# A change to a kernel

A Trainium2 kernel in raw Bass. Each change is traced through the code before it is run; then its result is given, and at the end why.

## The inputs

From the reference program:

~~~python
kernel_name = 'mk_prb_d2_jaxref_r8_f9c1cd'
~~~

The reference program's inputs, by name, type and shape:

~~~text
L0_attn_x: float32 [32, 256, 128]
L0_attn_Wq: float32 [128, 128]
L0_attn_bq: float32 [128]
L0_attn_Wdown: float32 [128, 32]
L0_attn_bdown: float32 [32]
L0_attn_Wup: float32 [32, 256]
L0_attn_bup: float32 [256]
L0_attn_Wout: float32 [128, 128]
L0_attn_bout: float32 [128]
L0_ffn_W_gate: float32 [128, 8]
L0_ffn_W_in: float32 [8, 128, 512]
L0_ffn_b_in: float32 [8, 512]
L0_ffn_W_out: float32 [8, 512, 128]
L0_ffn_b_out: float32 [8, 128]
L1_attn_W_in: float32 [128, 384]
L1_attn_b_in: float32 [384]
L1_attn_k0: float32 [1, 128, 128]
L1_attn_k1: float32 [1, 128, 128]
L1_attn_gamma: float32 [128]
L1_attn_beta: float32 [128]
L1_attn_W_out: float32 [128, 128]
L1_attn_b_out: float32 [128]
L1_ffn_gate_w: float32 [8, 128]
L1_ffn_w1: float32 [8, 128, 512]
L1_ffn_b1: float32 [8, 512]
L1_ffn_w2: float32 [8, 512, 128]
L1_ffn_b2: float32 [8, 128]
~~~

## The kernel

This version passes the check below. Parts that the changes do not touch are left out, as marked.

~~~python
import concourse.bass as bass
from concourse import mybir
from contextlib import ExitStack
P = 128
BATCH, TIME, D = 32, 256, 128
BLKS = TIME // P
NT = BATCH * BLKS
H, DH = 16, 8
LAT = 32
E, HID = 8, 512
MK = HID // P
FT = 256
FR = FT // P
NF = 2 * NT * P // FT + E - 1
NF1 = NT + E // 2
NFL = 2 * NF1
DR = D + 2
FILL = 8
NFILL = -(-NF * FT // (FILL * P))
# ... lines 20 to 24 left out
C_ID, C_TRI, C_R8, C_THR, C_IOTA = 0, P, 2 * P, 2 * P + E, 2 * P + E + 2 * NT * P // FT
C_END = C_IOTA + NFL + 2
NTHR = 2 * NT * P // FT
# ... lines 28 to 30 left out
WCAT = HID + MK * D + MK
NPAIR = NT // 2
NG = NT // 4
OWN = 11
H_DVE = 5
T_FIRST = 10
QKV_APART = T_FIRST + 2
HEADS_APART = T_FIRST - 3
def tiles_of(b):
    f0, f1 = (7 * (b - T_FIRST + i) // 2 for i in range(2))
    return [f for f in range(max(f0, 0), min(f1, NF))]
def qkv_at(b):
    return () if b < T_FIRST else (1, 2) if b == T_FIRST else (0, 1)
# ... lines 44 to 49 stand in the diff
R_FROM = 40
LAST_STEP = max(NPAIR + 3, T_FIRST + 2 * NF // 7)
def mixed_layers(nc, x, consts, w128, w32, rows, moe0, bout0, moe1, bout1, kpad0, kpad1, out):
    fp32, bf16, i32, u32 = mybir.dt.float32, mybir.dt.bfloat16, mybir.dt.int32, mybir.dt.uint32
    ALU, ACT, AX = mybir.AluOpType, mybir.ActivationFunctionType, mybir.AxisListType
    ds = bass.ds
    ctx = ExitStack()
    with ctx:
        def sb(name, shape, dt=fp32):
            return ctx.enter_context(nc.sbuf_tensor(name, shape, dt))
        def sem(name):
            return ctx.enter_context(nc.semaphore(name))
# ... lines 62 to 64 left out
        y_d = [dram(f"y_tok{n}", (2 * TOKS + FILL * P, D)) for n in range(2)]
        xt_d = dram("xt_d", (NG, P, 4 * P))
        bo3_d = [dram(f"bo3_{n}", (3, E * D), bf16) for n in range(2)]
        b3_d = dram("b3_d", (3, B_END), bf16)
        res_d = dram("res_d", (P, NT * D))
        X = sb("X", [P, NT, D])
        XN = sb("XN", [P, NT, DR])
        BG = sb("BG", [P, 16384])
        FF = sb("FF", [P, 8736])
# ... lines 74 to 79 stand in the diff
        wqkv = sb("wqkv", [P, 3 * D])
        b3 = sb("b3", [P, B_END], bf16)
        ones3 = sb("ones3", [P, P], bf16)
        bo = sb("bo", [P, 4, P], bf16)
        xg = sb("xg", [P, 2, 4 * P])
        xT = sb("xT", [P, 2, 4 * P])
        stats = sb("stats", [P, NT, 6])
        mean = sb("mean", [P, NT])
        rawv = sb("rawv", [P, NT])
        rstd = sb("rstd", [P, 2, NT])
        shift = sb("shift", [P, 2, NT])
        var = sb("var", [P, 2, NT])
        sdev = sb("sdev", [P, 2, NT])
        tmp = sb("tmp", [P, 2, NT])
        wt = sb("wt", [P, 2, NT])
        small = sb("small", [P, 6, E])
        best = sb("best", [P, 6, NT])
        idx = sb("idx", [P, 2, NT], u32)
        eid = sb("eid", [P, NFL], i32)
        yidx = sb("yidx", [P, 4, FR], u32)
        tags = sb("tags", [P, 2, NT], u32)
# ... lines 101 to 108 left out
        S = BG[:, 13312:14336].rearrange("p (s n) -> p s n", s=2)
# ... lines 110 to 124 left out
        inf = BG[0:1, 10432:10816]
        inr = BG[0:1, 10816:11200]
        in3 = BG[0:1, 11200:11776].bitcast(bf16).rearrange("p (i n) -> p i n", i=3)
        V = BG[:, 0:8192]
        X1 = BG[:, 8192:16384]
        R = V.rearrange("p (j d) -> p j d", d=D)
        WX = X1.rearrange("p (e n) -> p e n", e=E)
        X2 = X[:, :, :].rearrange("p j d -> p (j d)")
        Vj = V.rearrange("p (d j) -> p j d", j=NT)
# ... lines 134 to 142 stand in the diff
        hT = FF[:, 5664:7712].rearrange("p (s m n) -> p s m n", s=2, m=MK)
        ys = FF[:, 7712:8736].rearrange("p (s n) -> p s n", s=4)
        Y0f = FF[:, 0:8192].rearrange("p (s c n) -> p s c n", s=4, c=8)
        HT = FF[:, 0:8192].rearrange("p (g n) -> p g n", g=NG)
        rws = TPB[0:1, 0:R_END]
        qkv = TPB[:, 0:3072].rearrange("p (s t n) -> p s t n", s=4, t=2)
        pat = TPB[:, 3072:3072 + FILL * DR]
        rts = [[a[:, i * 512:(i + 1) * 512].rearrange("p (j e) -> p j e", e=E) for i in range(7)] for a in (FF, TPB)]
# ... lines 151 to 157 stand in the diff
        psC = [psQ, psA]
        psS = [psH[2], psH[3]]
        psO = [psH[2], psH[3], psQ, psA]
        psV = [psT, psY, psH[0], psH[1]]
        psP = psA
        s_x = [sem(f"x_loaded{i}") for i in range(4)]
        s_cst = sem("weights_loaded")
        s_w3 = sem("kv_weights_loaded")
        s_set = sem("setup_done")
# ... lines 167 to 194 left out
        s_rank = sem("route_counts_in")
        s_rows = sem("row_indices_ready")
        s_route = sem("routed")
        s_sc = [sem("early_rows_scattered"), sem("late_rows_scattered")]
        s_w = [sem(f"expert_tile_loaded{i}") for i in range(4)]
        s_xs = [sem(f"rows_loaded{i}") for i in range(4)]
        s_XT = sem("rows_transposed")
        s_xsT = sem("xsT_ready")
        s_H = sem("hidden_psum")
# ... lines 204 to 212 stand in the diff
        s_xp = [sem(f"xp_loaded{i}") for i in range(4)]
        s_qps = sem("qkv_psum")
        s_qkv = sem("qkv_ready")
        s_pp = sem("pool_product_halves")
        s_own = sem("vector_products_ready")
        s_S = sem("scores_psum")
        s_sub = sem("scores_ready")
        s_exp = sem("probs_ready")
        s_pv = sem("values_weighted")
# ... lines 222 to 226 left out
        s_comb = sem("combined")
        s_resst = sem("x1_stored")
        s_resld = sem("x1_loaded")
        s_hg = sem("gate_rows_of_scalar")
        s_hd = sem("gate_rows_of_vector")
        s_xnr = sem("layer1_rows_ready")
        s_xnl = sem("late_layer1_rows_ready")
        s_rev = sem("reversed_times_ready")
        s_pps = sem("projection_psum")
# ... lines 236 to 242 stand in the diff
        s_ctr = sem("conv_transposed")
        s_cT = sem("convT_ready")
        s_ops = sem("conv_out_psum")
        s_oev = sem("conv_out_added")
        s_out = sem("out_stored")
        block = ctx.enter_context(nc.Block())
        x_v = x.rearrange("b (k p) d -> p k b d", p=P)
        out_v = out.rearrange("b (k p) d -> p k b d", p=P)
        sx_v = [sorted_x[0][0:NF * FT, :].rearrange("(f p r) d -> f p r d", p=P, r=FR),
                sorted_x[1][0:NF1 * FT, :].rearrange("(f r p) d -> f p r d", p=P, r=FR)]
        fill_v = [t.rearrange("(c p r) d -> c p (r d)", p=P, r=FILL) for t in sorted_x]
        y_v = [t[0:2 * TOKS, :].rearrange("(p n) d -> p (n d)", p=P) for t in y_d]
        moe, bout_d, kpad = [moe0, moe1], [bout0, bout1], [kpad0, kpad1]
        YW = 8 * 2 * D
        def by_dve(g):
            return g % 4 == 3 or g % 4 == 1 and g < NG // 2
        def gate_rows(g):
            return (xg, xT)[g % 2][:, (g // 2) % 2, :]
        def outputs(layer, i):
# ... lines 262 to 270 stand in the diff
            return psH[(2 * G + half) % 3]
        def heads_bank(b):
            return psQ if b < HEADS_APART else psH[3]
        def wait(eng, s, n):
            if n > 0:
                eng.wait_ge(s, n)
        def qk_product(eng, b, t, h0=0, n=H):
            q = qkv[:, b % 4, t, h0 * DH:(h0 + n) * DH].rearrange("p (h e) -> p h e", h=n)
            k = qkv[:, b % 4, t, D:2 * D].rearrange("p (g e) -> p g e", g=H)
            o = t * 2048 + h0 * D
            return eng.tensor_tensor(
                prod[:, b % 2, o:o + n * D].rearrange("p (h g e) -> p h g e", h=n, g=H),
                q[:, :, None, :].to_broadcast([P, n, H, DH]), k[:, None, :, :].to_broadcast([P, n, H, DH]), ALU.mult)
        @block.sync
        def _(sp):
# ... lines 286 to 291 left out
            def load_xp(m):
                wait(sp, s_qps, 2 * (m - 4) + 2)
                sp.dma_start(xp[:, m % 4, :], xt_pairs[m // 2, m % 2, :, :]).then_inc(s_xp[m % 4], 16)
            sp.wait_ge(s_pat, 1)
            for c in range(NFILL - NG):
                fill(0, c)
            for g in range(NG):
                sp.wait_ge(s_xt, g + 1)
                sp.dma_start(xt_d[g, :, :], xT0[:, g % 8, :]).then_inc(s_xtst[g % 8], 16)
                fill(0, NFILL - NG + g)
# ... lines 302 to 306 left out
            for s in range(8):
                sp.wait_ge(s_xtst[s], 16 * (NG // 8))
# ... lines 309 to 312 left out
            def load_weights(f):
                e = sp.value_load(eid[0:1, f:f + 1], min_val=0, max_val=E - 1)
                sp.dma_start(wc[:, f % 4, :], moe[0][ds(e, 1), :, :].rearrange("a p n -> p (a n)"))\
                    .then_inc(s_w[f % 4], 16)
                sp.dma_start(bo[0:3, f % 4, :], bo3_d[0][:, ds(e * D, D)]).then_inc(s_w[f % 4], 16)
# ... lines 318 to 329 left out
            def expert_weights(e):
                sp.wait_ge(s_cev, 16)
                sp.dma_start(WX[:, e, :], moe[1][e, :, 0:1024]).then_inc(s_wx, 16)
# ... lines 333 to 337 left out
            def load_outputs(layer):
# ... lines 339 to 341 left out
                for i in range(8):
                    if layer == 0 and i == 4:
                        sp.wait_ge(s_sub, NPAIR)
                    if layer == 1 and i == 0:
                        sp.wait_ge(s_wd, NF1)
                    wait(sp, s_comb, 8 + i - 3 if layer == 1 and i >= 4 else 0)
# ... lines 348 to 359 left out
                    load_xp(b + 4)
                for f in tiles_of(b):
                    if f + 4 < NF:
                        tile_ahead(f + 4)
            load_outputs(0)
            for i in range(8):
                sp.wait_ge(s_comb, i + 1)
                sp.dma_start(res_d[:, i * 1024:(i + 1) * 1024], X2[:, i * 1024:(i + 1) * 1024]).then_inc(s_resst, 16)
# ... lines 368 to 386 stand in the diff
                load_rows(1, f)
                if f == R_FROM:
                    sp.wait_ge(s_resst, 16 * 8)
                    sp.wait_ge(s_cg, NG)
                if R_FROM <= f < R_FROM + 8:
                    i = f - R_FROM
                    sp.dma_start(V[:, i * 1024:(i + 1) * 1024], res_d[:, i * 1024:(i + 1) * 1024]).then_inc(s_resld, 16)
            load_outputs(1)
# ... lines 395 to 400 left out
        def _(pool):
# ... lines 402 to 410 left out
            def split(dst, src, left):
                plink(pool.tensor_copy(dst[:, 0, :], src))
                plink(pool.tensor_tensor(left, src, dst[:, 0, :], ALU.subtract))
# ... lines 414 to 424 left out
            for layer in range(2):
                pool.dma_start(bo3_d[layer].rearrange("i (e d) -> e i d", e=E), bias3[:, :, (1 + layer) * D:(2 + layer) * D])\
# ... lines 427 to 429 left out
            for c0, c1 in ((0, B_IN1), (B_O1, B_END)):
                pool.dma_start(b3[0:3, c0:c1], b3_d[:, c0:c1]).then_inc(s_b3, 16)
            pool.wait_ge(s_inf, 1)
            split(in3, inf, inr)
            pool.dma_start(b3_d[:, B_IN1:B_O1].rearrange("(a i) n -> a i n", a=1), in3).then_inc(s_b3xst, 16)
            pool.wait_ge(s_b3xst, 16)
            pool.dma_start(b3[0:3, B_IN1:B_O1], b3_d[:, B_IN1:B_O1]).then_inc(s_b3x, 16)
            def beside_tensor_engine(layer, n):
                if layer == 0:
                    if n >= 14 and n % 6 == 2:
                        b, half = divmod((n - 14) // 6, 2)
                        if half:
# ... lines 442 to 452 stand in the diff
                    pool.wait_ge(s_xnr, ROWS_PARTS)
                for k in range(2):
                    pool.wait_ge(s_rows, 2 * layer + k + 1)
                    for part, (j0, j1) in enumerate(((0, TAGS_EARLY), (TAGS_EARLY, NT))):
                        wait(pool, s_sc[part], 16 * (j1 - j0) * (2 * layer + k))
                        pool.tensor_copy(XN[:, j0:j1, D + 1], wt[:, k, j0:j1])
                        plink(pool.tensor_copy(XN[:, j0:j1, D].bitcast(u32), tags[:, k, j0:j1]))
                        if layer == 1 and part == 1:
                            pool.wait_ge(s_xnl, 1)
                        for j in range(j0, j1):
                            beside_tensor_engine(layer, k * NT + j)
                            pool.indirect_dma_start(
                                sorted_x[layer], bass.IndirectOffsetOnAxis(ap=idx[:, k, j:j + 1], axis=0),
                                XN[:, j, :], None).then_inc(s_sc[part], 16)
            def scatter_outputs(layer, f):
                G = TILES[layer] + f
                pool.wait_ge(s_yev, G + 1)
                for r in range(FR):
                    pool.indirect_dma_start(
                        y_d[layer], bass.IndirectOffsetOnAxis(ap=yidx[:, G % 4, r:r + 1], axis=0),
                        ys[:, G % 4, r * D:(r + 1) * D], None).then_inc(s_ysc[G % 4], 16)
# ... lines 474 to 485 left out
            for i in range(ADD_POOL):
# ... lines 487 to 489 left out
                plink(pool.tensor_tensor(xv, xv, y[:, :, D:2 * D], ALU.add))
                pool.tensor_tensor(xv, xv, y[:, :, 0:D], ALU.add).then_inc(s_comb, 1)
            for q in range(3):
                pool.wait_ge(s_shift, q + 1)
                for j in range(16 * q, 16 * q + 16):
                    t = pool.tensor_scalar(XN[:, j, 0:D], X[:, j, :], rstd[:, 0, j:j + 1], shift[:, 0, j:j + 1],
                                           ALU.mult, ALU.add)
                t.then_inc(s_xnr, 1)
            scatter(1)
            for f in range(NF1):
                scatter_outputs(1, f)
        @block.scalar
        def _(act):
# ... lines 503 to 507 left out
            for layer in range(2):
                act.dma_start(biasf[:, (1 + layer) * D:(2 + layer) * D], bout_d[layer]).then_inc(s_bf, 16)
            def copy_xT(layer, g):
                G = layer * NG + g
                act.wait_ge(s_tr, G + 1)
                if layer == 0:
                    wait(act, s_gate, G - 7)
                    wait(act, s_xtst[g % 8], 16 * (g // 8))
# ... lines 516 to 521 left out
            def rows_T(G):
                act.wait_ge(s_XT, G + 1)
                wait(act, s_H, 2 * (G - 2) + 2)
                act.copy(xsT[:, G % 2, :], psT[:, 0:FT]).then_inc(s_xsT, 1)
            def gelus(layer, f):
                G = TILES[layer] + f
                wait(act, s_Y, G - 1)
                for m in range(MK):
                    if m % 2 == 0:
                        act.wait_ge(s_H, 2 * G + 1 + m // 2)
                    bank, c0, b0 = hidden_bank(G, m // 2), (m % 2) * FT, HID + MK * D + m
                    if layer == 0:
                        g = act.activation(hT[:, G % 2, m, :], bank[:, c0:c0 + FT], ACT.Gelu,
                                           bias=wc[:, G % 4, b0:b0 + 1])
                    else:
                        for r in range(FR):
                            g = act.activation(hT[:, G % 2, m, r * P:(r + 1) * P], bank[:, c0 + r * P:c0 + (r + 1) * P],
                                               ACT.Gelu, bias=block_weights(f, r)[:, b0:b0 + 1])
                g.then_inc(s_gelu, 1)
            def expert_evac(G):
                act.wait_ge(s_Y, G + 1)
                wait(act, s_ysc[G % 4], 32 * (G // 4))
                act.copy(yidx[:, G % 4, :], xs[:, G % 4, :, D].bitcast(u32))
                for r in range(FR):
                    t = act.activation(ys[:, G % 4, r * D:(r + 1) * D], psY[:, r * D:(r + 1) * D], ACT.Copy,
                                       scale=xs[:, G % 4, r, D + 1:D + 2])
                t.then_inc(s_yev, 1)
            def evac_qkv(m, t):
                bank = qkv_bank(m, t)
                act.wait_ge(s_qps, 2 * m + t + 1)
                if t == 0:
                    wait(act, s_pv, m - 3)
                if m < OWN:
                    if t == 0:
                        wait(act, s_own, m - 1)
                    for dst, c in ((psH[m % 2][:, t * D:(t + 1) * D], 0), (qkv[:, m % 4, t, D:2 * D], D)):
                        act.copy(dst.rearrange("p (e h) -> p e h", e=DH),
                                 bank[:, c:c + D].rearrange("p (h e) -> p e h", e=DH))
                    act.copy(qkv[:, m % 4, t, 2 * D:3 * D], bank[:, 2 * D:3 * D]).then_inc(s_qkv, 1)
                else:
                    act.copy(qkv[:, m % 4, t, :], bank[:, 0:3 * D]).then_inc(s_qkv, 1)
            def pair_heads(b):
                act.wait_ge(s_ot, b + 1)
                wait(act, s_ao, b)
# ... lines 566 to 570 left out
            def pair_exp(b):
                act.wait_ge(s_sub, b + 1)
                wait(act, s_pv, b)
# ... lines 574 to 582 left out
            for g in range(12, NG):
# ... lines 584 to 592 left out
            for b in range(LAST_STEP + 1):
                tiles = tiles_of(b)
                if b == T_FIRST:
                    rows_T(0)
                    rows_T(1)
                for c in range(max(len(tiles), 3)):
# ... lines 599 to 608 left out
                    if c < len(tiles) and tiles[c] + 2 < NF:
                        rows_T(tiles[c] + 2)
# ... lines 611 to 620 left out
            for q in range(4):
                act.wait_ge(s_shift, q + 1)
                for g in range(4 * q, 4 * q + 4):
                    if not by_dve(g):
                        wait(act, s_tr, NG + g - 3 if g >= 4 else 0)
# ... lines 626 to 633 left out
            def reverse(g):
                act.copy(xT[:, g % 2, :].rearrange("p (k n) -> p k n", k=4),
                         HT[:, g, :].rearrange("p (k n) -> p k n", k=4)[:, :, ::-1]).then_inc(s_rev, 1)
            act.wait_ge(s_xt, 2 * NG)
# ... lines 638 to 643 left out
            for u in range(NT // 2):
# ... lines 645 to 647 left out
                act.wait_ge(s_pps, u + 1)
                act.copy(VX1j[:, 2 * u:2 * u + 2, :], psV[u % 4][:, :].rearrange("p (j n) -> p j n", j=2))\
                    .then_inc(s_pev, 1)
                if u % 2 == 1 and u // 2 + 2 < NG:
# ... lines 652 to 657 left out
            for f in range(NF1):
                gelus(1, f)
            def out_T(g):
                act.wait_ge(s_ctr, g + 1)
                wait(act, s_ops, g - 1)
                act.copy(xT[:, g % 2, :], psH[g % 2][:, :]).then_inc(s_cT, 1)
            for g in range(NG):
                out_T(g)
        @block.tensor
        def _(pe):
# ... lines 668 to 673 left out
            for c0, w in key_value(w3s[:, P:P + 2 * D]):
                t = pe.matmul(psT[:, c0:c0 + D], w3s[:, 0:P], w, start=True, stop=True)
            t.then_inc(s_wps, 1)
            one = ones[0:1, :]
            for (c0, w), (_, r) in zip(key_value(w3s[:, P:P + 2 * D]), key_value(rws[:, D:3 * D])):
                pe.matmul(psY[:, c0:c0 + D], one, r, start=True, stop=False)
                t = pe.matmul(psY[:, c0:c0 + D], bdn[:, :], w, start=False, stop=True)
# ... lines 681 to 684 left out
            def transposes_and_gates(layer, wg):
# ... lines 686 to 690 left out
                def gates(g):
                    pe.wait_ge(s_xt, NG * layer + g + 1)
                    if layer == 0 and g == 12:
                        pe.wait_ge(s_inf, 1)
                    for k in range(4):
                        j = 4 * g + k
                        bank, c0 = (psQ, j * E) if j < 48 else (psA, (j - 48) * E)
                        n = min(P, 512 - c0)
                        src = xT0[:, g % 8, :] if layer == 0 else HT[:, g, :]
                        t = pe.matmul(bank[:, c0:c0 + n], src[:, k * P:(k + 1) * P],
                                      w1s[:, wg:wg + n], start=True, stop=True)
                    t.then_inc(s_gate, 1)
                for g in range(NG):
                    if layer == 0:
                        bank = psH[g % 2]
                        pe.wait_ge(s_xn, g + 1)
                        wait(pe, s_xt, g - 1)
                    else:
                        bank = psH[g % 4]
                        made = len([n for n in range(g + 1) if by_dve(n) == by_dve(g)])
                        pe.wait_ge(s_hd if by_dve(g) else s_hg, made)
                        wait(pe, s_xt, NG + g - 3 if g >= 4 else 0)
                    for k in range(4):
                        src = XN[:, 4 * g + k, 0:D] if layer == 0 else gate_rows(g)[:, k * D:(k + 1) * D]
                        t = pe.transpose(bank[:, k * P:(k + 1) * P], src, ident)
# ... lines 716 to 718 left out
                gates(NG - 1)
# ... lines 720 to 723 left out
            def rows_X(layer, f):
                G = TILES[layer] + f
                pe.wait_ge(s_xs[G % 4], 16 * (G // 4 + 1))
                wait(pe, s_xsT, G)
                for r in range(FR):
                    t = pe.transpose(psT[:, r * P:(r + 1) * P], xs[:, G % 4, r, 0:D], ident)
                t.then_inc(s_XT, 1)
            def hidden(layer, f):
                G = TILES[layer] + f
                if layer == 0:
                    pe.wait_ge(s_w[f % 4], 32 * (f // 4 + 1))
                else:
                    pe.wait_ge(s_wd, f + 1)
                pe.wait_ge(s_xsT, G + 1)
                wait(pe, s_gelu, G - 1)
                if G < 2:
                    pe.wait_ge((s_own, s_sub)[G], OWN)
                for m in range(MK):
                    if m == MK // 2:
                        wait(pe, s_gelu, G)
                    bank, c0 = hidden_bank(G, m // 2), (m % 2) * FT
                    if layer == 0:
                        t = pe.matmul(bank[:, c0:c0 + FT], wc[:, G % 4, m * P:(m + 1) * P], xsT[:, G % 2, :],
                                      start=True, stop=True)
                    else:
                        for r in range(FR):
                            t = pe.matmul(bank[:, c0 + r * P:c0 + (r + 1) * P], block_weights(f, r)[:, m * P:(m + 1) * P],
                                          xsT[:, G % 2, r * P:(r + 1) * P], start=True, stop=True)
                    if m % 2 == 1:
                        t.then_inc(s_H, 1)
            def expert_out(layer, f):
# ... lines 755 to 768 stand in the diff
                wait(pe, s_xup, b)
                if b == HEADS_APART:
                    pe.wait_ge(s_sub, OWN - 1)
                for t in range(2):
                    i = pe.transpose(heads_bank(b)[:, t * P:(t + 1) * P], On[:, b % 3, t * P:(t + 1) * P], ident)
                i.then_inc(s_ot, 1)
            def heads_out(b):
                pe.wait_ge(s_otsb, b + 1)
                pe.matmul(heads_bank(b)[:, 0:256].rearrange("p (t d) -> p t d", t=2), ones3[:, :],
                          b3[:, None, B_O0:B_O0 + D].to_broadcast([P, 2, D]), start=True, stop=False)
# ... lines 779 to 784 left out
            def sum_products(b):
                pe.wait_ge(s_own, b + 1)
                wait(pe, s_sub, b - 1)
# ... lines 788 to 792 left out
            def qkv_tile(m, t):
                bank = qkv_bank(m, t)
                if t == 0:
                    pe.wait_ge(s_xp[m % 4], 16 * (m // 4 + 1))
                if m < QKV_APART:
                    wait(pe, s_qkv, 2 * m - 1 + t)
# ... lines 799 to 802 left out
                pe.matmul(bank[:, 0:3 * D], ones3[:, :], b3[:, B_QKV:B_QKV + 3 * D], start=True, stop=False)
                pe.matmul(bank[:, 0:3 * D], xp[:, m % 4, t * P:(t + 1) * P], wqkv[:, :], start=False, stop=True)\
# ... lines 805 to 814 left out
            for b in range(LAST_STEP + 1):
# ... lines 816 to 819 left out
                for c in range(max(len(tiles), 3)):
# ... lines 821 to 824 left out
                    if c < len(tiles):
                        hidden(0, tiles[c])
# ... lines 827 to 840 left out
            def project(u):
                wait(pe, s_pev, u - 3)
                pe.wait_ge(s_rev, u // 2 + 1)
                bank = psV[u % 4]
                pe.matmul(bank[:, :].rearrange("p (j n) -> p j n", j=2), ones3[:, :],
                          b3[:, None, B_IN1:B_IN1 + 2 * D].to_broadcast([P, 2, 2 * D]), start=True, stop=False)
                for k in range(2):
                    c0 = (2 * (u % 2) + k) * P
                    for q, rows in ((0, HT[:, u // 2, c0:c0 + P]), (1, xT[:, (u // 2) % 2, c0:c0 + P])):
                        c = (2 * k + q) * D
                        t = pe.matmul(bank[:, c:c + D], rows, w1s[:, W_IN1 + q * D:W_IN1 + (q + 1) * D],
                                      start=False, stop=(k == 1 and q == 1))
                t.then_inc(s_pps, 1)
            def project_gate2(g):
                wait(pe, s_gev, g - 1)
                bank = psH[2 + g % 2]
                pe.matmul(bank[:, :].rearrange("p (k d) -> p k d", k=4), ones3[:, :],
                          b3[:, None, B_IN1 + 2 * D:B_IN1 + 3 * D].to_broadcast([P, 4, D]), start=True, stop=False)
                for k in range(4):
                    t = pe.matmul(bank[:, k * P:(k + 1) * P], HT[:, g, k * P:(k + 1) * P],
# ... lines 861 to 864 left out
            for u in range(NT // 2):
                if u == COUNTS_AT:
                    route_counts(1)
                project(u)
                if u >= NT // 2 - NG + 2:
                    project_gate2(u - (NT // 2 - NG + 2))
            for g in range(NG - 2, NG):
                project_gate2(g)
            pe.wait_ge(s_pev, NT // 2)
            def convolution(cv):
# ... lines 875 to 889 stand in the diff
            convolution(0)
            pe.wait_ge(s_cev, 16)
            convolution(1)
            rows_X(1, 0)
            for f in range(NF1):
                if f + 1 < NF1:
                    rows_X(1, f + 1)
                hidden(1, f)
                if f > 0:
                    expert_out(1, f - 1)
            expert_out(1, NF1 - 1)
            def out_tiles_T(g):
                pe.wait_ge(s_cg, g + 1)
                wait(pe, s_cT, g - 1)
                for k in range(4):
                    t = pe.transpose(psH[g % 2][:, k * P:(k + 1) * P], X[:, 4 * g + k, :], ident)
                t.then_inc(s_ctr, 1)
            def out_project(g):
                pe.wait_ge(s_cT, g + 1)
                wait(pe, s_oev, g - 3)
                bank = psO[g % 4]
                pe.matmul(bank[:, :].rearrange("p (k d) -> p k d", k=4), ones3[:, :],
                          b3[:, None, B_O1:B_O1 + D].to_broadcast([P, 4, D]), start=True, stop=False)
                for k in range(4):
                    t = pe.matmul(bank[:, k * P:(k + 1) * P], xT[:, g % 2, k * P:(k + 1) * P],
# ... lines 915 to 917 left out
            for g in range(NG):
                if g + 1 < NG:
# ... lines 920 to 922 left out
        def _(dve):
# ... lines 924 to 930 left out
            def stats_of(src, j0, j1, loads=False):
                for j in range(j0, j1):
                    if loads and j % 16 == 0:
                        dve.wait_ge(s_x[j // 16], 16)
                    t = dve.bn_stats(stats[:, j, :], src[:, j, :])
                link(t)
            def variance(j0, j1, norms):
                me, qe, mo, qo = (stats[:, j0:j1, i] for i in (1, 2, 4, 5))
                mn, rv, tm = mean[:, j0:j1], rawv[:, j0:j1], tmp[:, 0, j0:j1]
                dve.tensor_tensor(mn, me, mo, ALU.add)
                dve.tensor_tensor(rv, qe, qo, ALU.add)
                link(dve.tensor_tensor(tm, me, mo, ALU.subtract))
                link(dve.scalar_tensor_tensor(out=tm, in0=tm, scalar=0.25, in1=tm, op0=ALU.mult, op1=ALU.mult))
                link(dve.scalar_tensor_tensor(out=rv, in0=rv, scalar=1.0 / D, in1=tm, op0=ALU.mult, op1=ALU.add))
                t = dve.tensor_scalar(var[:, 0, j0:j1], rv, 1.0, EPS, ALU.mult, ALU.add)
                if norms == 2:
                    t = dve.tensor_scalar(var[:, 1, j0:j1], rv, 1.0 + EPS, EPS * EPS, ALU.mult, ALU.add)
                t.then_inc(s_var, 1)
            def inverse_root(n, j0, j1, norms):
# ... lines 950 to 955 left out
                link(dve.scalar_tensor_tensor(out=r, in0=t, scalar=1.5, in1=r, op0=ALU.add, op1=ALU.mult))
                return dve.scalar_tensor_tensor(
                    out=shift[:, 0:norms, j0:j1], in0=mean[:, None, j0:j1].to_broadcast([P, norms, j1 - j0]), scalar=-0.5,
                    in1=r, op0=ALU.mult, op1=ALU.mult)
            def norm_rows(j):
                return dve.tensor_scalar(XN[:, j, 0:D], X[:, j, :], rstd[:, 0, j:j + 1], shift[:, 0, j:j + 1],
                                         ALU.mult, ALU.add)
# ... lines 963 to 969 left out
            def bt(ap, n):
                return ap[:, :, None].to_broadcast([P, NT, n])
            def be(ap):
                return ap[:, None, :].to_broadcast([P, NT, E])
            def route_scores():
                dve.wait_ge(s_gate, NG)
# ... lines 976 to 980 left out
            def choose(j0, j1):
# ... lines 982 to 985 left out
                ranks = rank8[:, None, :].to_broadcast([P, n, E])
                def bn(ap):
                    return ap[:, :, None].to_broadcast([P, n, E])
                dve.wait_ge(s_gate, NG + j1 // 4)
# ... lines 990 to 994 left out
                for v, c, oh in ((v1, c1, oh1), (v2, c2, oh2)):
# ... lines 996 to 1001 left out
                    if oh is oh1:
                        link(dve.scalar_tensor_tensor(out=L, in0=oh, scalar=-BIG, in1=L, op0=ALU.mult, op1=ALU.add))
# ... lines 1004 to 1006 left out
                link(dve.tensor_tensor(Mk, oh1, oh2, ALU.add))
            def route_best(layer, n):
# ... lines 1009 to 1015 left out
                if n == 0:
                    link(dve.scalar_tensor_tensor(out=rt_L, in0=oh, scalar=-BIG, in1=rt_L, op0=ALU.mult, op1=ALU.add))
            def route_weights(layer):
                if layer == 0:
                    dve.wait_ge(s_ex, 1)
                    link(dve.tensor_scalar(tb, ta, 1.0, None, ALU.add))
                    link(dve.reciprocal(wt[:, 0, :], tb))
                    link(dve.tensor_tensor(wt[:, 1, :], ta, wt[:, 0, :], ALU.mult))
                else:
                    dve.wait_ge(s_ex, 3)
                    link(dve.tensor_reduce(m1, rts[1][6], AX.X, ALU.add))
                    link(dve.scalar_tensor_tensor(out=m1, in0=m1, scalar=1e-9, in1=ta, op0=ALU.mult, op1=ALU.add))
                    link(dve.tensor_scalar(m1, m1, 1.0, None, ALU.add))
                    link(dve.reciprocal(wt[:, 0, :], m1))
                    link(dve.tensor_tensor(wt[:, 1, :], ta, wt[:, 0, :], ALU.mult))
            def route_ranks(layer):
                _, oh1, oh2, _, Mk, C, _ = rts[layer]
                if layer == 0:
                    link(dve.tensor_tensor(ta, m2, m1, ALU.subtract))
                    dve.sem_inc(s_rin, 1)
                    link(dve.tensor_tensor(Mk, oh1, oh2, ALU.add))
                for e in range(E):
                    sc = dve.tensor_tensor_scan(C[:, :, e], ones[:, 0:NT], Mk[:, :, e], 0.0, ALU.mult, ALU.add)
                link(sc)
                dve.tensor_copy(small[:, 0, :], C[:, NT - 1, :]).then_inc(s_rank, 1)
            def route_offsets(layer):
# ... lines 1042 to 1044 left out
                n, rows = ((NTHR // 2, FT), (NTHR, P))[layer]
                cmp = rcmp[:, 0:E * n].rearrange("p (e q) -> p e q", e=E)
                link(dve.scalar_tensor_tensor(out=cmp, in0=tot[:, :, None].to_broadcast([P, E, n]), scalar=float(FT // rows),
                                              in1=thr[:, None, 0:n].to_broadcast([P, E, n]), op0=ALU.mult, op1=ALU.is_gt))
                link(dve.tensor_reduce(nt, cmp, AX.X, ALU.add))
                link(dve.tensor_tensor_scan(end, ones[:, 0:E], nt, 0.0, ALU.mult, ALU.add))
                link(dve.tensor_tensor(off, end, nt, ALU.subtract))
                link(dve.tensor_scalar(off, off, float(rows), -1.0, ALU.mult, ALU.add))
                link(dve.tensor_tensor(off, off, base, ALU.add))
                link(dve.tensor_tensor(C, C, be(off), ALU.add))
            def route_rows(layer):
                rt_L, oh1, oh2, t0, _, C, _ = rts[layer]
                n = (NF, NFL)[layer]
                for k, oh in ((0, oh1), (1, oh2)):
                    link(dve.tensor_tensor(t0, C, oh, ALU.mult))
                    link(dve.tensor_reduce(ta, t0, AX.X, ALU.add))
# ... lines 1061 to 1063 left out
                link(dve.tensor_tensor(ecmp, iota[:, 0:n, None].to_broadcast([P, n, E]),
                                       end[:, None, :].to_broadcast([P, n, E]), ALU.is_ge))
                ef = rt_L.rearrange("p j e -> p (j e)")[:, 0:n]
                link(dve.tensor_reduce(ef, ecmp, AX.X, ALU.add))
                dve.tensor_scalar(eid[:, 0:n], ef, float(E - 1), None, ALU.min).then_inc(s_route, 1)
            def own_product(b):
                dve.wait_ge(s_qkv, 2 * b + 2)
                n = DH // 2
                for t in range(2):
                    for e0 in (0, n):
# ... lines 1074 to 1076 left out
                        i = dve.tensor_tensor(
                            prod[:, b % 2, o:o + n * H * H].rearrange("p (e h g) -> p e h g", e=n, h=H),
                            q[:, :, :, None].to_broadcast([P, n, H, H]), k[:, :, None, :].to_broadcast([P, n, H, H]),
# ... lines 1080 to 1082 left out
            def scores(b):
# ... lines 1084 to 1087 left out
                else:
                    dve.wait_ge(s_pp, 2 * (b - OWN) + 2)
                    dve.wait_ge(s_v, mine[b])
                    link(dve.tensor_reduce(S[:, b % 2, :], prod[:, b % 2, :].rearrange("p (n d) -> p n d", d=DH),
                                           AX.X, ALU.add))
# ... lines 1093 to 1098 left out
                wait(dve, s_sub, b)
                link(dve.tensor_reduce(Mx, raw, AX.X, ALU.max))
                dve.tensor_tensor(S3, raw, Mx[:, :, None].to_broadcast([P, 2 * H, H]), ALU.subtract).then_inc(s_sub, 1)
            def weighted(b):
                dve.wait_ge(s_exp, b + 1)
                summed = mark(dve.tensor_reduce(Sm, psP[:, :].rearrange("p (n g) -> p n g", g=H), AX.X, ALU.add))
                for t in range(2):
                    v = qkv[:, b % 4, t, 2 * D:3 * D].rearrange("p (e g) -> p e g", e=DH)
                    for h0 in (0, H // 2):
                        n, o, so = H // 2, t * 2048 + h0 * D, t * 256 + h0 * H
                        i = dve.tensor_tensor(
                            prodv[:, o:o + n * D].rearrange("p (h e g) -> p h e g", h=n, e=DH),
                            psP[:, so:so + n * H].rearrange("p (h g) -> p h g", h=n)[:, :, None, :]
                            .to_broadcast([P, n, DH, H]),
                            v[:, None, :, :].to_broadcast([P, n, DH, H]), ALU.mult)
# ... lines 1114 to 1117 left out
                reduced = mark(dve.tensor_reduce(O, prodv.rearrange("p (n g) -> p n g", g=H), AX.X, ALU.add))
# ... lines 1119 to 1121 left out
            def by_sums(b):
                dve.wait_ge(s_v, divided[b])
                wait(dve, s_ot, b - 2)
                dve.tensor_tensor(On[:, b % 3, :].rearrange("p (n e) -> p n e", e=DH), O.rearrange("p (n e) -> p n e", e=DH),
                                  Rc[:, :, None].to_broadcast([P, 2 * H, DH]), ALU.mult).then_inc(s_on, 1)
            def combine(layer, dst, i):
# ... lines 1128 to 1130 left out
                link(dve.tensor_tensor(dv, dv, y[:, :, D:2 * D], ALU.add))
                dve.tensor_tensor(dv, dv, y[:, :, 0:D], ALU.add).then_inc(s_comb, 1)
# ... lines 1133 to 1135 left out
            for a in (bo[:, :, :], ones3[:, :]):
                i = dve.memset(a, 0.0)
            link(i)
            dve.memset(ones3[0:3, :], 1.0).then_inc(s_b3set, 1)
            dve.wait_ge(s_w3, 16)
            dve.tensor_copy(bdn[:, :], w3s[:, P + 2 * D:P + 2 * D + 1].to_broadcast([LAT, P])).then_inc(s_set, 1)
# ... lines 1142 to 1151 left out
            dve.tensor_copy(kvf, psY[0:1, 0:2 * D]).then_inc(s_kv, 1)
# ... lines 1153 to 1168 left out
            for s in range(8):
                dve.wait_ge(s_xtst[s], 16 * (NG // 8))
# ... lines 1171 to 1180 left out
            for q in range(4):
# ... lines 1182 to 1191 left out
                for g in (4 * q + 1, 4 * q + 3):
                    if by_dve(g):
                        wait(dve, s_tr, NG + g - 3 if g >= 4 else 0)
                        for k in range(4):
                            j = 4 * g + k
                            t = dve.tensor_scalar(gate_rows(g)[:, k * D:(k + 1) * D], X[:, j, :], rstd[:, 1, j:j + 1],
                                                  shift[:, 1, j:j + 1], ALU.mult, ALU.add)
# ... lines 1199 to 1203 left out
            choose(TAGS_EARLY, NT)
            route_ranks(1)
            route_weights(1)
            route_offsets(1)
            route_rows(1)
            for j in range(TAGS_EARLY, NT):
                t = norm_rows(j)
            t.then_inc(s_xnl, 1)
            dve.wait_ge(s_xnr, ROWS_PARTS)
# ... lines 1213 to 1219 stand in the diff
                    .then_inc(s_gev, 1)
            def conv_gate(cv, n, gate):
                dve.wait_ge(s_cmm, 16 * cv + n + 1)
                sl = slice(512 * n, 512 * n + 512)
                dve.tensor_tensor(V[:, sl], psC[n % 2][:, :], gate[:, sl], ALU.mult).then_inc(s_cev, 1)
            dve.wait_ge(s_pev, NT // 2)
            dve.wait_ge(s_gev, NG)
            for n in range(D // 8):
                conv_gate(0, n, X1)
# ... lines 1229 to 1247 stand in the diff
                dve.wait_ge(s_H, 2 * (G - 2) + 2)
                dve.tensor_copy(xsT[:, G % 2, :], psT[:, 0:FT]).then_inc(s_xsT, 1)
            def expert_evac(f):
                G = NF + f
# ... lines 1252 to 1267 stand in the diff
                if f + 2 < NF1:
                    rows_T(f + 2)
                if f + 3 < NF1:
# ... lines 1271 to 1278 stand in the diff
                    rv = R[:, 8 * i:8 * i + 8, :]
                    t = dve.tensor_tensor(rv, rv, XN[:, 8 * i:8 * i + 8, 0:D], ALU.add)
            link(t)
            expert_evac(NF1 - 1)
            def block_out(g):
                dve.wait_ge(s_ops, g + 1)
                rv = R[:, 4 * g:4 * g + 4, :].rearrange("p a d -> p (a d)")
                dve.tensor_tensor(rv, rv, psO[g % 4][:, :], ALU.add).then_inc(s_oev, 1)
            for g in range(4):
                block_out(g)
            for i in range(8):
                dve.wait_ge(s_oev, 2 * i + 2)
                combine(1, R, i)
                for g in (2 * i + 4, 2 * i + 5):
                    if g < NG:
                        block_out(g)
def kernel(**inputs):
# ... lines 1296 to 1300 left out
    consts = _np.concatenate([
        _np.eye(P), _np.triu(_np.ones((P, P)), 1), _np.tile(_np.arange(E, 0, -1), (P, 1)),
        _np.tile(FT * _np.arange(NTHR), (P, 1)), _np.tile(_np.arange(NFL), (P, 1)),
        -1.0 * (_np.arange(P)[:, None] >= [[1, 2]])], 1).astype(_np.float32)
    def experts(w_in, b_in, w_out):
        return _np.concatenate([w_in, w_out.reshape(E, MK, P, D).transpose(0, 2, 1, 3).reshape(E, P, MK * D),
                                b_in.reshape(E, MK, P).transpose(0, 2, 1)], 2)
# ... lines 1308 to 1332 left out
~~~

## The check

Each version is built for the chip and then run in the instruction-level simulator with its race detector on. The run must end, and the outputs must be finite and agree with the reference within bounds. A version can fail by a data race, a semaphore race, a deadlock, NaN or inf, wrong values, a read of memory that it has not written, or a refusal by the build. The simulator fills memory that was never written with NaN and refuses most reads of bytes that still belong to an earlier tile. The race detector takes semaphore waits and drains, with what follows from them, as order. Queue order serves between TensorE's matmuls and transposes, except in the row-tile case below; on another engine it does not order a compute instruction's write after an earlier compute instruction's read, whatever the distance. It also counts as data races, when nothing orders them, two engines on one PSUM bank and 32-partition quadrant, reads included; two matmuls from different row tiles of one tiling mode into one bank and quadrant; and two Pool instructions in which different Q7 cores both read or both write the same 16 partitions, the cores being counted from each operand's start partition. A wait on an engine's compute instruction covers its earlier compute instructions. Most reads of SBUF or PSUM bytes last written under another tensor's name are refused, padding included.

## Change 1, to the kernel above

~~~diff
--- before.py
+++ after.py
@@ -44,6 +44,7 @@
 FIRST = tuple((j, j + 16) for j in range(0, NT, 16))
 ROWS_PARTS = 3
 TAGS_EARLY = 48
+TPS = 5
 ADD_POOL = 6
 COUNTS_AT = 5
 TILES = (0, NF, NF + NF1)
@@ -74,6 +75,7 @@
         TPB = sb("TPB", [P, 3072 + FILL * DR])
         cst = sb("cst", [P, C_END])
         w1s = sb("w1s", [P, W_END])
+        bix = sb("bix", [P, E, MK])
         w3s = sb("w3s", [LAT, LAT + 2 * D + P - LAT + 1])
         ones = sb("ones", [P, P])
         bdn = sb("bdn", [LAT, P])
@@ -134,9 +136,8 @@
         VX1j = BG[:, :].rearrange("p (d j) -> p j d", j=NT)
         X2j = X2.rearrange("p (d j) -> p j d", j=NT)
         wb = [a[:, i * 1028:(i + 1) * 1028] for a in (FF, TPB) for i in range(4)]
-        box = xg[:, 0, :].bitcast(bf16).rearrange("p (e n) -> p e n", e=E)
-        bix = xg[:, 1, 0:E * MK].rearrange("p (e m) -> p e m", e=E)
-        bot = xg[:, 1, 2 * E * MK:2 * E * MK + 256].bitcast(bf16).rearrange("p (s n) -> p s n", s=4)
+        box = xg.rearrange("p s (e n) -> p (s e) n", n=D)
+        ysum = xT[:, 0, :].rearrange("p (s n) -> p s n", s=2)
         wc = FF[:, 0:4112].rearrange("p (s n) -> p s n", s=4)
         xs = FF[:, 4112:4112 + 4 * FR * DR].rearrange("p (s r n) -> p s r n", s=4, r=FR)
         xsT = FF[:, 5152:5664].rearrange("p (s n) -> p s n", s=2)
@@ -151,7 +152,8 @@
         rcmps = [a[:, 3072:3072 + NF * E] for a in (FF, TPB)]
         ecmps = [rcmps[0], TPB[:, 1024:1024 + NFL * E]]
         patr = pat.rearrange("p (r d) -> p r d", r=FILL)
-        tp = [a.rearrange("p (c n) -> p c n", c=8) for a in (TPB[:, 0:2048], TPB[:, 2048:4096], FF[:, 5664:7712])]
+        tp = [a.rearrange("p (c n) -> p c n", c=8) for a in (TPB[:, 0:2048], TPB[:, 2048:4096], FF[:, 5664:7712],
+                                                    FF[:, 0:2048], FF[:, 2048:4096])]
         ps = [ctx.enter_context(nc.psum_tensor(f"ps{i}", [P, 512], fp32)) for i in range(8)]
         psH = ps[0:4]
         psT, psY, psQ, psA = ps[4:8]
@@ -204,9 +206,9 @@
         s_gelu = sem("hidden_ready")
         s_wx = sem("all_expert_weights_loaded")
         s_bx = sem("all_expert_biases_loaded")
-        s_bz = sem("expert_bias_rows_cleared")
         s_wd = sem("tile_weights_copied")
         s_Y = sem("expert_out_psum")
+        s_yb = sem("expert_out_biased")
         s_yev = sem("expert_out_ready")
         s_ysc = [sem(f"expert_out_scattered{i}") for i in range(4)]
         s_yl = [sem(f"token_outputs_loaded{i}") for i in range(8)]
@@ -236,7 +238,7 @@
         s_pev = sem("projection_ready")
         s_gps = sem("second_gate_psum")
         s_gev = sem("second_gate_ready")
-        s_tp = [sem(f"toeplitz_loaded{i}") for i in range(3)]
+        s_tp = [sem(f"toeplitz_loaded{i}") for i in range(TPS)]
         s_cmm = sem("conv_psum")
         s_cev = sem("conv_ready")
         s_cg = sem("conv_gathered")
@@ -262,9 +264,6 @@
             return Y1[:, i % 4, :, :] if layer == 1 else Y0f[:, i, :, :] if i < 4 else Y0[:, i % 4, :, :]
         def block_weights(f, r):
             return wb[(2 * f + r) % 8]
-        def block_biases(f):
-            s = 2 * (f % 4)
-            return bo[:, s:s + 2, :] if s < 4 else bot[:, s - 4:s - 2, :]
         def qkv_bank(m, t):
             return (psT, psY)[t] if m < QKV_APART else psQ
         def hidden_bank(G, half):
@@ -368,19 +367,18 @@
             def conv_matrices(cv):
                 for n in range(D // 8):
                     N = 16 * cv + n
-                    wait(sp, s_cmm, N - 2)
+                    wait(sp, s_cmm, N - TPS + 1)
                     if N == 2:
                         sp.wait_ge(s_gps, NG)
                     src = bass.AP(kpad[cv].tensor, n * (8 * 3 * TAPS) + cv, [[1, P], [3 * TAPS, 8], [1, 2 * P]])
-                    sp.dma_start(tp[N % 3], src).then_inc(s_tp[N % 3], 16)
-                    if cv == 1 and 2 <= n < 2 + E:
-                        expert_weights(n - 2)
+                    sp.dma_start(tp[N % TPS], src).then_inc(s_tp[N % TPS], 16)
+                    if cv == 1 and 5 <= n < 5 + E:
+                        expert_weights(n - 5)
             sp.wait_ge(s_zf[1], 16 * NFILL)
             sp.wait_ge(s_route, 2)
             conv_matrices(0)
-            sp.wait_ge(s_bz, 1)
-            sp.dma_start(box[0:3, :, :], bo3_d[1].rearrange("i (e d) -> i e d", e=E)).then_inc(s_bx, 16)
-            sp.dma_start(bix, moe[1][:, :, HID + MK * D:WCAT].rearrange("e p m -> p e m")).then_inc(s_bx, 16)
+            sp.dma_start(box, bass.AP(bout_d[1].tensor, 0, [[0, P], [D, E], [1, D]])).then_inc(s_bx, 16)
+            sp.dma_start(bix[:, :, :], moe[1][:, :, HID + MK * D:WCAT].rearrange("e p m -> p e m")).then_inc(s_bx, 16)
             conv_matrices(1)
             for f in range(4, NF1):
                 sp.wait_ge(s_yev, NF + f - 3)
@@ -442,11 +440,6 @@
                             wait(pool, s_pv, b)
                         else:
                             pool.wait_ge(s_own, b + 2)
-                elif n < 34:
-                    if n >= 6 and n % 4 == 2:
-                        pool.wait_ge(s_pps, min(14 + n // 2, NT // 2))
-                elif n >= 40 and n % 6 == 4:
-                    pool.wait_ge(s_cmm, min((n - 40) // 3 + 1, 2 * D // 8))
             def scatter(layer):
                 pool.wait_ge(s_zf[layer], 16 * NFILL)
                 if layer == 1:
@@ -755,14 +748,15 @@
                 G = TILES[layer] + f
                 pe.wait_ge(s_gelu, G + 1)
                 wait(pe, s_yev, G)
-                pe.matmul(psY[:, 0:FT].rearrange("p (r d) -> p r d", r=FR), ones3[:, :],
-                          bo[:, G % 4, None, :].to_broadcast([P, FR, D]) if layer == 0 else block_biases(f),
-                          start=True, stop=False)
+                if layer == 0:
+                    pe.matmul(psY[:, 0:FT].rearrange("p (r d) -> p r d", r=FR), ones3[:, :],
+                              bo[:, G % 4, None, :].to_broadcast([P, FR, D]), start=True, stop=False)
                 for r in range(FR):
                     for m in range(MK):
                         t = pe.matmul(psY[:, r * P:(r + 1) * P], hT[:, G % 2, m, r * P:(r + 1) * P],
                                       (wc[:, G % 4, :] if layer == 0 else block_weights(f, r))[:, HID + m * D:HID + (m + 1) * D],
-                                      start=False, stop=(r == FR - 1 and m == MK - 1))
+                                      start=(layer == 1 and m == 0),
+                                      stop=(m == MK - 1 and (layer == 1 or r == FR - 1)))
                 t.then_inc(s_Y, 1)
             def heads_T(b):
                 pe.wait_ge(s_on, b + 1)
@@ -875,15 +869,15 @@
                 diag = P if cv == 0 else 0
                 for n in range(D // 8):
                     N = 16 * cv + n
-                    pe.wait_ge(s_tp[N % 3], 16 * (N // 3 + 1))
+                    pe.wait_ge(s_tp[N % TPS], 16 * (N // TPS + 1))
                     wait(pe, s_cev, N - 1)
                     for k in range(8):
                         col, bank = 512 * n + 64 * k, psC[n % 2]
                         n0, n1 = (2 * NT, NT + NT // 2) if k < 7 else (NT, NT // 2)
                         c0 = k * NT + NT // 2
-                        pe.matmul(bank[:, k * NT:k * NT + n0], tp[N % 3][:, k, diag:diag + P], V[:, col:col + n0],
+                        pe.matmul(bank[:, k * NT:k * NT + n0], tp[N % TPS][:, k, diag:diag + P], V[:, col:col + n0],
                                   start=True, stop=False)
-                        t = pe.matmul(bank[:, c0:c0 + n1], tp[N % 3][:, k, P - diag:2 * P - diag], V[:, col:col + n1],
+                        t = pe.matmul(bank[:, c0:c0 + n1], tp[N % TPS][:, k, P - diag:2 * P - diag], V[:, col:col + n1],
                                       start=False, stop=True)
                     t.then_inc(s_cmm, 1)
             pe.wait_ge(s_rows, 4)
@@ -1213,7 +1207,6 @@
             dve.wait_ge(s_xnl, 1)
             dve.wait_ge(s_tr, 2 * NG)
             dve.wait_ge(s_resst, 16 * 8)
-            dve.memset(xg[:, :, :], 0.0).then_inc(s_bz, 1)
             for g in range(NG):
                 dve.wait_ge(s_gps, g + 1)
                 dve.tensor_copy(X2j[:, 4 * g:4 * g + 4, :], psH[2 + g % 2][:, :].rearrange("p (j n) -> p j n", j=4))\
@@ -1229,19 +1222,17 @@
             def tile_weights(f):
                 for r in range(FR):
                     e = dve.value_load(eid[0:1, 2 * f + r:2 * f + r + 1], min_val=0, max_val=E - 1)
-                    t = dve.tensor_copy(block_biases(f)[:, r:r + 1, :], box[:, ds(e, 1), :])
                     w = block_weights(f, r)
                     dve.tensor_copy(w[:, HID + MK * D:WCAT].rearrange("p (a m) -> p a m", a=1), bix[:, ds(e, 1), :])
                     t = dve.tensor_copy(w[:, 0:HID + MK * D].rearrange("p (a n) -> p a n", a=1), WX[:, ds(e, 1), :])
                 t.then_inc(s_wd, 1)
             for n in range(D // 8):
                 conv_gate(1, n, X2)
-                if n == 12:
-                    dve.wait_ge(s_bx, 32)
-                    dve.wait_ge(s_wx, 16 * E)
-                if n in (12, 14):
-                    tile_weights((n - 12) // 2)
             dve.wait_ge(s_cev, 32)
+            dve.wait_ge(s_bx, 32)
+            dve.wait_ge(s_wx, 16 * E)
+            tile_weights(0)
+            tile_weights(1)
             def rows_T(f):
                 G = NF + f
                 dve.wait_ge(s_XT, G + 1)
@@ -1252,16 +1243,27 @@
                 dve.wait_ge(s_Y, G + 1)
                 dve.wait_ge(s_ysc[G % 4], 32 * (G // 4))
                 dve.tensor_copy(yidx[:, G % 4, :], xs[:, G % 4, :, D].bitcast(u32))
+                yb = ysum[:, f % 2, :]
                 for r in range(FR):
-                    t = dve.tensor_scalar(ys[:, G % 4, r * D:(r + 1) * D], psY[:, r * D:(r + 1) * D],
+                    e = dve.value_load(eid[0:1, 2 * f + r:2 * f + r + 1], min_val=0, max_val=E - 1)
+                    t = dve.tensor_tensor(yb[:, r * D:(r + 1) * D].rearrange("p (a n) -> p a n", a=1),
+                                          psY[:, r * D:(r + 1) * D].rearrange("p (a n) -> p a n", a=1),
+                                          box[:, ds(e, 1), :], ALU.add)
+                t.then_inc(s_yb, 1)
+                dve.wait_ge(s_yb, f + 1)
+                for r in range(FR):
+                    t = dve.tensor_scalar(ys[:, G % 4, r * D:(r + 1) * D], yb[:, r * D:(r + 1) * D],
                                           xs[:, G % 4, r, D + 1:D + 2], None, ALU.mult)
                 t.then_inc(s_yev, 1)
             def gather_outputs(g):
                 dve.tensor_copy(X[:, 4 * g:4 * g + 4, :], Vj[:, 4 * g:4 * g + 4, :]).then_inc(s_cg, 1)
-            tile_weights(2)
             gather_outputs(0)
+            gather_outputs(1)
+            gather_outputs(2)
+            gather_outputs(3)
             rows_T(0)
             rows_T(1)
+            tile_weights(2)
             for f in range(NF1):
                 if f > 0:
                     expert_evac(f - 1)
@@ -1271,8 +1273,8 @@
                     if f > 0:
                         dve.wait_ge(s_gelu, NF + f)
                     tile_weights(f + 3)
-                if 0 < f < 2 * NG and f % 2 == 0:
-                    gather_outputs(f // 2)
+                if f % 2 == 0 and f // 2 + 4 < NG:
+                    gather_outputs(f // 2 + 4)
                 if f >= NF1 - 18 and f % 2 == 0 and f < NF1 - 2:
                     i = (f - NF1 + 18) // 2
                     dve.wait_ge(s_resld, 128)
~~~

### Trace

1. The hunks, in order.
 - Adds `TPS = 5`.
 - New SBUF tensor `bix` [P, 8, 4].
 - `box` becomes all of `xg`, fp32. `ysum` becomes `xT[:, 0, :]` as two slots of 256. `bot` goes.
 - `tp` gains `FF[:, 0:2048]` and `FF[:, 2048:4096]`.
 - Semaphores: `s_bz` goes, `s_yb` comes, `s_tp` grows to 5. `block_biases` goes.
 - SP: Toeplitz loads go modulo 5, `expert_weights` moves to n 5..12, and the `box` and `bix` DMAs change.
 - Pool: layer-1 throttle waits on `s_pps` and `s_cmm` go.
 - PE: `expert_out` drops the bias matmul in layer 1, and `convolution` goes modulo 5.
 - DVE: the `xg` memset goes, `tile_weights(0)` and `(1)` move behind `s_cev` 32, `expert_evac` adds the bias through `ysum`, and the gathers and `tile_weights(2)` move.

2. Toeplitz ring. Load N goes into slot N % 5 after `wait(sp, s_cmm, N - TPS + 1)`. N=5 waits for 1, so product 0 is done; N=17 waits for 13, so product 12 is done; N=31 waits for 27, so product 26 is done. PE waits `16 * (N // TPS + 1)`: N=5 waits for 32 on `s_tp[0]`. The second increment on one semaphore is issued only after PE consumed the first load, so one DMA per semaphore is in flight.

3. Do slots 3 and 4 overwrite live `HT` (FF 0:8192)? They are first written at N=3 and N=4, after SP passed `sp.wait_ge(s_gps, NG)` at N=2. `project_gate2(NG-1)` is issued on PE after all gates and projects, and `project` waits on `s_rev`, so the ScalarE reads of `HT` are covered too. The ring ends at column 4096 and `xs` starts at 4112, so they stay disjoint.

4. Ring against `wb`. `tile_weights(0)` and `(1)` write FF 0:4112, which now overlaps slots 3 and 4. They stand after `dve.wait_ge(s_cev, 32)`, and every `conv_gate` waited on `s_cmm`, so the last product has finished reading. `tile_weights(2)` writes TPB 0:2056 behind the same wait.

5. `expert_weights` at n 5..12 covers e 0..7. Its `s_cev` 16 depends only on convolution 0, whose loads were all issued earlier. No cycle appears.

6. `box`. `xg` is [P, 2, 512], and (s e) with n=128 gives strides that merge into [P, 8, 128]. The source AP `[[0, P], [D, E], [1, D]]` has the same shape and dtype, and it repeats a source only, which the Trainium skill's DMA page allows. `xg` last held gate rows, read by PE transposes; SP's `s_gps` NG wait covers those and, through `s_hg`, their writers. With the memset gone nothing else printed writes `xg` there. DVE reads after `s_bx` 32, the full count of both DMAs. `bix` is loaded in full before its read, behind the same wait.

7. Space. `bix` adds 128 bytes per partition. The printed tensors come near 209 KB, but `W_END` and other allocations are left out, so the total cannot be formed.

8. `expert_out` in layer 1 has `start=(layer == 1 and m == 0)` for each r. The start at r=1 clears the bits of the whole bank, as the skill's PSUM page states, but not the data. Half r=0 is already complete, and r=1 accumulates on its own columns. The values stay right. The new DVE add has one PSUM and one SBUF input and writes SBUF, which is legal.

9. `ysum` inside the loop. The add writes `yb`, `dve.wait_ge(s_yb, f + 1)` follows, then the multiply reads it. Slot f % 2 is rewritten two tiles later: for f=2 DVE first waits `s_Y` NF+3, and PE issued that product after `wait(pe, s_yev, G)` with G=NF+2, which means evacuation 1 finished. The write after read is ordered. The first use of `xT` is also ordered, since PE's projections precede `s_Y`.

10. Does `ysum` still live when `xT` gets its next user? ScalarE's `out_T(0)` runs `act.wait_ge(s_ctr, g + 1)`, a `wait` on `s_ops` with -1 (none), then `act.copy(xT[:, g % 2, :], ...)`: all 512 columns of `xT[:, 0, :]`. `s_ctr` comes from PE's `out_tiles_T(0)`, which waits for `s_cg` 1 (given at the first gather, before the tile loop) and nothing from `s_cT`. Before it stands `expert_out(1, NF1 - 1)`.

11. NF1 = 64 + 4 = 68. `expert_out(1, 67)` waits `s_yev` NF+67, which covers evacuations 0..66. Evacuation 67 starts on DVE only after that product gives `s_Y`. It writes and reads `ysum[:, 1, :]`, that is `xT[:, 0, 256:512]`. From the same product two branches run: PE transposes, then the ScalarE copy into `xT[:, 0, :]`; and DVE add, `s_yb`, multiply. ScalarE waits on neither `s_yb` nor `s_yev`, and PE does not wait on `s_yev` NF+68 before the transposes. The lines left out after `out_project` have room for its tail and the first call only; the bodies of `out_tiles_T` and `out_T` are printed whole up to their increments. Nothing orders the DVE accesses against the ScalarE write. Before the change DVE did not touch `xT` here.

12. Remaining places. The removed Pool waits guarded pacing only: the scatters read `XN` and `idx`, which the new code does not rewrite. Gathers: 0..3 come first, then f=0..22 gives 4..15, 16 in total, before SP's `s_cg` NG at f=40. They write `X` after `s_cev` 32, so the gate reads are done. `rows_T(0)` and `(1)` ahead of `tile_weights(2)` need only `s_XT`, and `hidden(1, 0)` finds `s_wd` at 2. No deadlock.

13. Weighing. Values, semaphores and progress trace clean. The one fault found is step 11: the last biased tile in `xT[:, 0, 256:512]` against `out_T(0)`, absent from every wait chain whatever the timing. The forecast is a data race on SBUF.

Verdict before the run: it fails with a data race (chance of passing: 7 in 100).

### Result

The version failed with a data race.

~~~text
RaceCondition: Single-core race (core 0)
WRITE(xT) without proper synchronization with prior op WRITE(xT) which is Activation instruction #1460, but this WRITE is only synchronized with Activation instructions through #1459.
Prior Instruction I-6515 : ACT TensorCopy wait:S[conv_transposed]>=1 out=[dt.float32@xT_set:[[1024, 128], [1, 512]]] in=[dt.float32@ps0_set:[[512, 128], [1, 512]]]  update:S[convT_ready]++1
Current Instruction I-19812 : DVE TensorTensor out=[dt.float32@xT_set+256:[[1024, 128], [1, 128]]] in=[dt.float32@ps5_set:[[512, 128], [1, 128]], dt.float32@xg_set:R[DVE_tmp_19817][[1024, 128], [1, 128]]] op=AluOpType.add 
~~~

## Trying a fix

Step 11 found this: the message pairs ScalarE's `out_T(0)` copy over all 512 columns of `xT` slot 0 with DVE's bias add at `xT_set+256`, `ysum` slot 1, tile 67. ScalarE must wait for that tile's multiply; `s_yb` covers only the add, `s_yev` both.

~~~diff
--- before.py
+++ after.py
@@ -651,4 +651,5 @@
             for f in range(NF1):
                 gelus(1, f)
+            act.wait_ge(s_yev, NF + NF1)
             def out_T(g):
                 act.wait_ge(s_ctr, g + 1)
~~~

`s_yev` reaches NF + NF1 = 139 only with the last multiply of tile 67, so the add and both reads of `ysum` precede the first `out_T` copy. ScalarE has then issued its last gelus, and evacuation 67 needs nothing from `out_T`, so no cycle forms. No later increment of `s_yev` is printed and no space is added. The remaining risk is a fault in the tail that the race hid, such as wrong values. Chance of passing: 88 in 100.

The patched version passed the check.

The pass confirms that a wait for evacuation 67 ends the race, and no second fault appeared; the patched version was not run on a chip. The patch cures the fault. It gives up the overlap of the first output copies with the last evacuation and keeps the whole change. Another place to mend, untested, is `ys`: its slots also hold 256 fp32 columns, so the sums could be scaled there.

## Why change 1 failed

The deciding rule is the check's: semaphore waits, with what follows from them, give order between engines, and no chain joined these two. Before the change these lines needed none, because the last evacuation scaled `psY` straight into `ys` and left `xT` to the output transposes.

A chip is exposed too, since the Trainium skill's architecture overview calls unsynced concurrent access to the same memory a real hazard. The copy could replace the sums before the multiply reads them, or the sums could replace transposed rows before `out_project` reads them.

The trace in hindsight. Step 11 decided it, with the pair, the columns and the missing order that the message shows; step 10 found the ScalarE copy. The result bears out step 11's reading, which rested in part on the number of left-out lines after `out_project`, that no unseen wait closes the pair. The pass of the patched version bears out step 13's view that values and progress were sound apart from this race.

Step 7's "near 209 KB" is not contradicted: the printed `sb` shapes, without `w1s` and `b3`, whose `W_END` and `B_END` are left out, add to 206,988 bytes. The printed uses of `b3` name 3D, D, 3D and D columns, 1024 bf16 or 2,048 bytes if they are disjoint, which makes 209,036. The size of `b3` is an inference, and `w1s` stays uncounted, as the step said.

Step 12's "guarded pacing only" leaned on the partly printed Pool code. Its claim that `rows_T(0)` and `(1)` "need only `s_XT`" is false as written: `rows_T` also has `dve.wait_ge(s_H, 2 * (G - 2) + 2)`. For these two tiles that asks for at most 2 * NF, which layer 0's products already gave, so the conclusion of no deadlock stands.

Step 3's "The ring ends at column 4096" holds only for the two new slots: slot 2 of the ring is `FF[:, 5664:7712]`. That slot starts past `xs`, which ends at column 5152, so the ring and `xs` are disjoint as the step concludes.

To carry over. When a loop's scratch is placed in a buffer that the next phase rewrites, check the last trip: a wait made before the last product covers only the evacuations before it, so look for one that covers the final evacuation.
